# A change to a kernel

A Trainium2 kernel in raw Bass. Each change is traced through the code before it is run; then its result is given, and at the end why.

## The inputs

From the reference program:

~~~python
kernel_name = 'mk_sandwich_d2_jaxref_r8_e8e8c6'
~~~

The reference program's inputs, by name, type and shape:

~~~text
L0_attn_x: float32 [4, 512, 256]
L0_attn_W_in: float32 [1156, 256]
L0_attn_conv_w: float32 [640, 4]
L0_attn_conv_b: float32 [640]
L0_attn_A_log: float32 [4]
L0_attn_dt_bias: float32 [4]
L0_attn_D: float32 [4]
L0_attn_W_out: float32 [256, 512]
L0_ffn_W1: float32 [1024, 256]
L0_ffn_W2: float32 [256, 1024]
L0_ffn_W3: float32 [1024, 256]
L1_attn_memory: float32 [256, 128]
L1_attn_Wq: float32 [1024, 256]
L1_attn_Wk: float32 [1024, 128]
L1_attn_Wv: float32 [1024, 128]
L1_attn_Wo: float32 [256, 1024]
L1_attn_log_beta: float32 [8]
L1_attn_g_state: float32 [256]
L1_attn_b_state: float32 [256]
L1_attn_g_mem: float32 [128]
L1_attn_b_mem: float32 [128]
L1_ffn_ln1_w: float32 [256]
L1_ffn_ln2_w: float32 [256]
L1_ffn_kv_d_w: float32 [256, 64]
L1_ffn_q_d_w: float32 [256, 64]
L1_ffn_k_u_w: float32 [64, 128]
L1_ffn_v_u_w: float32 [64, 256]
L1_ffn_q_u_w: float32 [64, 128]
L1_ffn_rope_k_w: float32 [256, 128]
L1_ffn_rope_q_w: float32 [64, 128]
L1_ffn_o_w: float32 [256, 256]
L1_ffn_sh_gate: float32 [256, 128]
L1_ffn_sh_up: float32 [256, 128]
L1_ffn_sh_down: float32 [128, 256]
L1_ffn_r_gate: float32 [7, 256, 128]
L1_ffn_r_up: float32 [7, 256, 128]
L1_ffn_r_down: float32 [7, 128, 256]
L1_ffn_router_w: float32 [256, 7]
L1_ffn_router_b: float32 [7]
~~~

## The kernel

This version passes the check below. Parts that the changes do not touch are left out, as marked.

~~~python
from contextlib import ExitStack
import itertools
import numpy as np
import concourse.bass as bass
from concourse import mybir
F32 = mybir.dt.float32
BF16 = mybir.dt.bfloat16
ALU = mybir.AluOpType
ACT = mybir.ActivationFunctionType
AX = mybir.AxisListType
P = 128
B, S, D = 4, 512, 256
TPB = S // P
TILES = B * TPB
KD = D // P
# ... lines 16 to 19 left out
HID = 1024
HT = HID // P
NHM, NMEM, MD = 8, 256, 128
KN = NMEM // P
STEPS = 3
NHA, HDA, LAT = 16, 16, 64
NG = 4
NEXP, NR, INTER = 8, 7, 128
# ... lines 28 to 30 left out
VEC = {}
# ... lines 32 to 38 left out
def at(i, per, n):
    return i * per + n
# ... lines 41 to 57 left out
def ssm_block(nc, T, dram):
    X, ident, tri, vec, w_in, w_out = (T[n] for n in ("X", "ident", "tri", "vec", "w_in", "w_out"))
    col = lambda name: vec[:, VEC[name][0]:VEC[name][1]]
    sems = []
    with ExitStack() as ctx:
        def sb(name, shape, dt=F32):
            return ctx.enter_context(nc.sbuf_tensor(name, shape, dt))
        def sem(name):
            sems.append(nc.alloc_semaphore(name=name))
            return sems[-1]
        bank = [ctx.enter_context(nc.psum_tensor(f"m_bank{i}", [P, 512], F32)) for i in range(8)]
# ... lines 69 to 152 left out
        def _(dve):
# ... lines 154 to 208 left out
            def chunks(b, more):
# ... lines 210 to 245 left out
                def chunk_stats(t):
                    dve.wait_ge(o_done, at(b, TPB, t + 1))
                    norm_stats(dve, bank[7][:, 0:D], ostats[:], omv[:]).then_inc(omv_ready, 1)
# ... lines 249 to 348 left out
        def _(act):
            act.wait_ge(T["s_small"], 16 * len(LOAD_SMALL))
            act.activation(neg_a[:], col("A_log"), ACT.Exp).then_inc(a_ready, 1)
# ... lines 352 to 372 left out
            def chunks(b, more):
                def chunk_inputs(t):
# ... lines 375 to 378 left out
                    act.activation(xt[:, t % 2, :], bank[2][:], ACT.Copy).then_inc(xt_ready, 1)
# ... lines 380 to 389 left out
                def chunk_columns(t):
# ... lines 391 to 393 left out
                    act.activation(yzT[:], bank[6][:], ACT.Copy).then_inc(yzT_ready, 1)
                chunk_inputs(0)
                chunk_inputs(1)
                for t in range(TPB):
                    act.wait_ge(yv_ready, at(b, TPB, t + 1))
                    act.activation(ysq[:], yv[:], ACT.Square, scale=float(DI) ** -0.5, accum_out=ms[:]).then_inc(ms_ready, 1)
# ... lines 400 to 413 left out
        def _(pe):
# ... lines 415 to 421 left out
            def projections(b, first):
# ... lines 423 to 428 left out
                for j in range(CJ):
                    n = P if j < NH0 else DS
                    c0 = DI + j * P if j < NH0 else 2 * DI + (j - NH0) * DS
# ... lines 432 to 517 left out
def ffn_block(nc, T):
    X, ident, w1, w3, fly, had = (T[n] for n in ("X", "ident", "w1", "w3", "fly", "had"))
    with ExitStack() as ctx:
# ... lines 521 to 524 left out
        bank = [ctx.enter_context(nc.psum_tensor(f"f_bank{i}", [P, 512], F32)) for i in range(8)]
# ... lines 526 to 533 left out
        hidden = sb("f_hidden", [P, HT, S])
# ... lines 535 to 545 left out
        GATE, UP, ROWS, OUT = 0, 2, 4, 6
# ... lines 547 to 603 left out
        def _(act):
# ... lines 605 to 608 left out
            def group(g, final):
                for j in range(HT):
# ... lines 611 to 613 left out
                    act.activation(act_gate[:, j % 2, :], bank[GATE + j % 2][:], ACT.Silu).then_inc(gate_ready, 1)
# ... lines 615 to 617 left out
            for j in range(HT // 2):
                act.wait_ge(had_done, j + 1)
                act.activation(w2h[:, 2 * j:2 * j + 2, :], bank[j][:], ACT.Copy,
                               scale=float(HID) ** -0.5).then_inc(w2h_ready, 1)
# ... lines 622 to 664 left out
def memory_weights_block(nc, T):
    memory, wq, wk, wv, wo, ident, vec, G1, G2, G3 = (T[n] for n in (
        "memory", "wq", "wk", "wv", "wo", "ident", "vec", "G1", "G2", "G3"))
    col = lambda name: vec[:, VEC[name][0]:VEC[name][1]]
    with ExitStack() as ctx:
# ... lines 670 to 673 left out
        bank = [ctx.enter_context(nc.psum_tensor(f"w_bank{i}", [P, 512], F32)) for i in range(8)]
# ... lines 675 to 719 left out
        def _(act):
            act.activation(beta[:], col("log_beta"), ACT.Exp).then_inc(beta_ready, 1)
            act.wait_ge(mnT_in_psum, 1)
            act.activation(mnT[:], bank[0][:, 0:NMEM], ACT.Identity, scale=col("g_mem"),
                           bias=col("b_mem")).then_inc(mnT_ready, 1)
            act.wait_ge(half_beta, 1)
            for j in range(NHM // 2):
                act.wait_ge(kv_done, 2 * j + 1)
                for i in range(2):
                    last = act.activation(KT[:, 2 * j + i, :], bank[2 * j][:, i * NMEM:(i + 1) * NMEM], ACT.Copy,
                                          scale=beta[:, 2 * j + i:2 * j + i + 1])
                last.then_inc(kt_ready, 1)
            for n, (G, h) in enumerate(products):
                if n % 2 == 0:
                    act.wait_ge(g_done, n + 1)
                    act.activation(G[:, h, :, :], bank[n % 8][:], ACT.Copy).then_inc(act_out, 1)
# ... lines 736 to 773 left out
        self.first, self.last = self.step == 0, self.step == STEPS - 1
def memory_block(nc, T):
    X, ident, vec, G1, G2, G3 = (T[n] for n in ("X", "ident", "vec", "G1", "G2", "G3"))
    col = lambda name, k: vec[:, VEC[name][0] + k:VEC[name][0] + k + 1]
    with ExitStack() as ctx:
# ... lines 779 to 782 left out
        bank = ctx.enter_context(nc.psum_tensor("r_bank", [P, 8, 512], F32))
        SC, TB, ROWS, OUT = 0, 4, 6, 7
# ... lines 785 to 842 left out
        def _(dve):
# ... lines 844 to 899 left out
            def out_stats(a):
# ... lines 901 to 903 left out
                norm_stats(dve, bank[:, OUT, 0:D], ostats[:], omv[:]).then_inc(ostats_ready, 1)
# ... lines 905 to 1065 left out
        def _(act):
            def tile_columns(a):
# ... lines 1068 to 1073 left out
                for i in range(KD):
                    last = act.activation(xnT[:, a.tile % 2, i, :], bank[:, ROWS, i * P:(i + 1) * P], ACT.Identity,
                                          scale=col("g_state", i), bias=col("b_state", i))
# ... lines 1077 to 1094 left out
            def newton_root(a, k):
# ... lines 1096 to 1098 left out
                act.activation(root[:, a.lane], s2[:, a.lane], ACT.Sqrt, scale=1.0 / NMEM).then_inc(root_ready[k], 1)
# ... lines 1100 to 1140 left out
        def _(pe):
            def tile_transpose(a):
# ... lines 1143 to 1147 left out
                for i in range(KD):
                    last = pe.transpose(bank[:, ROWS, i * P:(i + 1) * P], xn[:, a.tile % 2, i * P:(i + 1) * P], ident[:])
# ... lines 1150 to 1165 left out
            def transpose(a, *pairs):
                if not a.live:
                    return
                for p in pairs:
                    if a.m * NPAIR + p >= 2:
                        pe.wait_ge(wT_ready, of_unit(a, NPAIR, p - 1))
                    for _ in range(WARM[p]):
                        pe.matmul(bank[:, TB + p % 2, 0:NMEM], ident[:], G1[:, 0, 0, :], start=True, stop=True)
                    pe.wait_ge(dve_weights, of_unit(a, len(DVE_HEADS), sum(h <= 2 * p + 1 for h in DVE_HEADS)))
                    if any(h // 2 == p for h in ACT_HEADS):
                        pe.wait_ge(act_weights, of_unit(a, len(ACT_HEADS), sum(h <= 2 * p + 1 for h in ACT_HEADS)))
                    for i in range(4):
                        h, piece = 2 * p + i // KN, i % KN
                        last = pe.transpose(bank[:, TB + p % 2, i * P:(i + 1) * P], u[a.lane][:, h, piece * P:(piece + 1) * P],
                                            ident[:])
                    last.then_inc(wT_in_psum, 1)
            def output(a, *pairs):
                if not (a.live and a.last):
                    return
                for p in pairs:
# ... lines 1186 to 1188 left out
                    for i in range(4):
                        h, piece = 2 * p + i // KN, i % KN
                        last = pe.matmul(bank[:, OUT, 0:D], wT[:, a.lane, h, piece, :], G3[:, h, piece, :],
                                         start=h == 0 and piece == 0, stop=h == NHM - 1 and piece == KN - 1)
# ... lines 1193 to 1204 left out
def experts_block(nc, T, out):
    X, ident, vec = T["X"], T["ident"], T["vec"]
    kvq_d, k_pe, q_pe, q_rot, rk_pe, rk_rot = (T[n] for n in ("kvq_d", "k_pe", "q_pe", "q_rot", "rk_pe", "rk_rot"))
    cos_t, sin_t, v_u, o_w = (T[n] for n in ("cos_t", "sin_t", "v_u", "o_w"))
    router, before = T["router"], T["before"]
    gate, up, down = T["gate"], T["up"], T["down"]
    col = lambda name, k: vec[:, VEC[name][0] + k:VEC[name][0] + k + 1]
    HA = HDA + 1
    SLOT = 32
    LOOKS = [[(3, 0)], [(2, 0), (0, 3 * P)], [(1, 0)]]
    NL = 4 * len(LOOKS)
    TURNS = [(3, 0), (3, 1), (3, 2), (3, 3), (2, 0), (2, 1), (2, 2), (0, 0), (1, 0), (1, 1)]
    NT = len(TURNS)
    TURNED = (4, 8, 10)
    SEEN = (4, 4, 4, 4, 8, 8, 8, 8, 12, 12)
    P_AT = [4 * P + 3 * P, 8 * P, 4 * P, 0]
# ... lines 1221 to 1246 stand in the diff
            return ctx.enter_context(nc.sbuf_tensor(name, shape, dt))
        def sem(name):
# ... lines 1249 to 1255 stand in the diff
        rstd = sb("e_rstd", [P, TPB])
        var = sb("e_var", [P, TPB])
        rms = sb("e_rms", [P, TPB])
        omv = sb("e_omv", [P, TPB, 2])
        orstd = sb("e_orstd", [P, TPB])
        x0 = sb("e_x0", [P, TPB, D])
        h_rows = [sb(f"e_h_rows{i}", [P, TPB, D]) for i in range(2)]
        xr = sb("e_xr", [P, TPB, D])
        xT = sb("e_xT", [P, KD, S])
        hT = sb("e_hT", [P, KD, S])
        lat = sb("e_lat", [P, S])
        part_a = sb("e_part_a", [P, 2, S])
        part_b = sb("e_part_b", [P, 2, S])
        KT = sb("e_KT", [P, NG // 2, S])
        QT = sb("e_QT", [P, NG, S])
        V = sb("e_V", [P, TPB, NHA, SLOT])
        NM = sb("e_NM", [P, TPB, 4])
        seen = sb("e_seen", [P, 4, S])
        rows_p = sb("e_rows_p", [P, 4, P_COLS])
        turned = T["mem_arena"][:, 0:4 * P_COLS]
        PT = []
        for kb, c0 in enumerate((0, 16 * P, 28 * P, 36 * P)):
            PT.append(turned[:, c0:c0 + 4 * (TPB - kb) * P].rearrange("p (j q) -> p j q", j=4))
        OT = sb("e_OT", [P, S])
        den = sb("e_den", [P, TPB, 4, 1])
        AO = sb("e_AO", [P, TPB, D])
        AOT = sb("e_AOT", [P, KD, S])
        act_gate = sb("e_act_gate", [P, 2, S])
        squares = act_gate[:].rearrange("p a (t d) -> p (a t) d", d=D)
        hidden = AOT
        ms = sb("e_ms", [P, TPB])
        r3 = sb("e_r3", [P, TPB])
        logits = sb("e_logits", [P, TPB, NR])
        expl = sb("e_expl", [P, TPB, NR])
        prob = sb("e_prob", [P, TPB, NR])
        above = sb("e_above", [P, TPB, NR, NR])
        tie = sb("e_tie", [P, TPB, NR, NR])
        rank = sb("e_rank", [P, TPB, NR])
        w = sb("e_w", [P, TPB, NR])
        wsum = sb("e_wsum", [P, TPB, 1])
        names = ("zeros", "stats", "rms", "xr", "xT_in_psum", "xT", "lat_done", "lat", "a_done", "b_done", "parts", "kq",
                 "v_done", "v", "look", "take", "exp", "tr", "copied", "pv_done", "ot", "o_rows", "ao", "aot_in_psum", "aot",
                 "proj_done", "h", "ms", "r3", "hn", "hT_in_psum", "hT", "logits_done", "logits", "expl", "gate_done",
                 "up_done", "act_gate", "gated", "hidden", "down_done", "acc", "ostats", "orstd", "x_out")
        R = {n: sem("e_" + n) for n in names}
# ... lines 1301 to 1312 stand in the diff
        def _(dve):
            dve.wait_ge(T["s_moe"], 16 * len(LOAD_MOE))
            def row_stats(b):
                for t in range(TPB):
                    dve.bn_stats(stats[:, t, :], X[:, b * TPB + t, :])
                dve.drain()
# ... lines 1319 to 1321 left out
            def rms_rows(b):
                dve.wait_ge(R["rms"], b + 1)
                if b == 1:
                    dve.wait_ge(R["xT_in_psum"], 1)
                elif b:
                    dve.wait_ge(R["hT_in_psum"], b - 1)
                for t in range(TPB):
                    last = dve.tensor_scalar(xr[:, t, :], X[:, b * TPB + t, :], mv[:, t, 0:1], rms[:, t:t + 1],
                                             ALU.subtract, ALU.mult)
                last.then_inc(R["xr"], 1)
            def normed_rows(b):
                for t in range(TPB):
                    dve.tensor_scalar(x0[:, t, :], X[:, b * TPB + t, :], mv[:, t, 0:1], rstd[:, t:t + 1], ALU.subtract,
# ... lines 1335 to 1341 stand in the diff
                dve.scalar_tensor_tensor(part_a[:, n % 2, :], a_bank, scale, cos_t[:], ALU.mult, ALU.mult)
                dve.wait_ge(R["b_done"], at(b, NP, n + 1))
                dve.scalar_tensor_tensor(part_b[:, n % 2, :], b_bank, scale, sin_t[:], ALU.mult,
                                         ALU.mult).then_inc(R["parts"], 1)
            def take(a, g, *ns):
                for n in ns:
                    L = seq(a, g) * NL + n
                    dve.wait_ge(R["look"], L + 1)
                    if L >= 4:
                        dve.wait_ge(R["exp"], L - 3)
                    j = n % 4
# ... lines 1353 to 1365 stand in the diff
                dve.tensor_tensor(heads[:, :, :, g % 2, :], o[:, :, :, 0:HDA], den[:].to_broadcast([P, TPB, 4, HDA]),
                                  ALU.mult).then_inc(R["ao"], 1)
# ... lines 1368 to 1374 stand in the diff
                dve.tensor_scalar(expl[:], expl[:], 1.0, None, ALU.add)
                dve.drain()
                dve.reciprocal(prob[:], expl[:])
                dve.drain()
                p_j = prob[:].unsqueeze(2).to_broadcast([P, TPB, NR, NR])
                p_e = prob[:].unsqueeze(3).to_broadcast([P, TPB, NR, NR])
# ... lines 1381 to 1383 left out
                dve.tensor_tensor(tie[:], tie[:], before[:, :, 0:NR].unsqueeze(1).to_broadcast([P, TPB, NR, NR]),
# ... lines 1385 to 1396 left out
                dve.scalar_tensor_tensor(w[:], w[:], 1.0 / 16.0, wsum[:].to_broadcast([P, TPB, NR]), ALU.mult, ALU.mult)
                dve.drain()
            def gated(b, e):
                dve.wait_ge(R["act_gate"], at(b, NEXP, e + 1))
                dve.scalar_tensor_tensor(act_gate[:, e % 2, :], act_gate[:, e % 2, :], 1.0, bank[gate_bank(b, e)], ALU.add,
                                         ALU.mult).then_inc(R["gated"], 1)
            def hide(b, e):
                dve.wait_ge(R["up_done"], at(b, NEXP, e + 1))
                dve.wait_ge(R["gated"], at(b, NEXP, e + 1))
                dve.tensor_tensor(hidden[:, e % 2, :], bank[up_bank(b, e)], act_gate[:, e % 2, :],
                                  ALU.mult).then_inc(R["hidden"], 1)
            def combine(b, e, half):
                dve.wait_ge(R["down_done"], at(b, NEXP * 2, e * 2 + half + 1))
                for t in (2 * half, 2 * half + 1):
                    share = 1.0 / 16.0 if e == 0 else w[:, t, e - 1:e]
                    last = dve.scalar_tensor_tensor(h_rows[b % 2][:, t, :], bank[down_bank(b, half)][:, t % 2 * D:(t % 2 + 1) * D],
                                                    share, h_rows[b % 2][:, t, :], ALU.mult, ALU.add)
                last.then_inc(R["acc"], 1)
            def out_stats(b):
                dve.wait_ge(R["acc"], at(b, NEXP * 2, NEXP * 2))
# ... lines 1417 to 1432 left out
            def middle(b):
                more = b + 1 < B
                if b >= 0:
                    for t in range(TPB):
                        if t % 2 == 0:
                            dve.wait_ge(R["proj_done"], at(b, 2, t // 2 + 1))
                        dve.tensor_tensor(h_rows[b % 2][:, t, :], x0[:, t, :], bank[2 + t // 2][:, t % 2 * D:(t % 2 + 1) * D],
# ... lines 1440 to 1442 left out
                    if more:
                        dve.wait_ge(R["xT_in_psum"], b + 2)
# ... lines 1445 to 1459 left out
            def overlap(b):
                a, work = b + 1, b >= 0
                for g in range(NG):
                    e0, e1 = 2 * g, 2 * g + 1
                    take(a, g, 0, 1)
                    if work and g:
                        combine(b, e0 - 2, 1)
# ... lines 1467 to 1493 stand in the diff
                        rms_rows(a + 1)
                if work:
                    combine(b, 6, 1)
                    combine(b, 7, 0)
                divide(a, NG - 1)
                if work:
                    combine(b, 7, 1)
            def experts(b):
                for e in range(NEXP):
                    gated(b, e)
                    if e == 0:
                        choose(b)
                    if e:
                        combine(b, e - 1, 0)
                    hide(b, e)
                    if e:
                        combine(b, e - 1, 1)
                    if e == 1:
                        out_rows(b - 1)
                combine(b, NEXP - 1, 0)
                combine(b, NEXP - 1, 1)
# ... lines 1515 to 1530 left out
        def _(pool):
# ... lines 1532 to 1548 left out
            def add_parts(b):
                for n, (kind, g) in enumerate(PARTS):
                    pool.wait_ge(R["parts"], at(b, NP, n + 1))
                    pool.tensor_tensor((QT if kind == "q" else KT)[:, g, :], part_a[:, n % 2, :], part_b[:, n % 2, :],
                                       ALU.add).then_inc(R["kq"], 1)
# ... lines 1554 to 1566 left out
            pool.memset(V[:], 0.0)
            pool.memset(ms[:], 0.0)
            pool.drain()
            pool.memset(V[:, :, :, HDA:HA], 1.0).then_inc(R["zeros"], 1)
# ... lines 1571 to 1578 left out
            inner_norm(B - 1)
            out_norm(B - 2)
            out_norm(B - 1)
        @block.scalar
        def _(act):
# ... lines 1584 to 1590 stand in the diff
                act.activation(lat[:], bank[4], ACT.Copy).then_inc(R["lat"], 1)
            def values(b):
                if b == 0:
                    act.wait_ge(R["zeros"], 1)
                for n in range(2):
# ... lines 1596 to 1602 stand in the diff
                for n in range(2):
                    act.wait_ge(R["aot_in_psum"], at(b, 2, n + 1))
                    for t in (2 * n, 2 * n + 1):
                        last = act.activation(AOT[:, :, t * P:(t + 1) * P],
                                              bank[n][:, t % 2 * D:(t % 2 + 1) * D].rearrange("p (k q) -> p k q", k=KD),
                                              ACT.Copy)
                    last.then_inc(R["aot"], 1)
            def mean_squares(b):
                for t in range(TPB):
                    act.wait_ge(R["h"], at(b, TPB, t + 1))
                    act.activation(squares[:, t, :], h_rows[b % 2][:, t, :], ACT.Square, scale=float(D) ** -0.5,
                                   accum_out=ms[:, t:t + 1]).then_inc(R["ms"], 1)
            def route(b):
                act.wait_ge(R["hT_in_psum"], b + 1)
                for k in range(KD):
                    last = act.activation(hT[:, k, :], bank[2 + k], ACT.Copy, scale=col("ln2_w", k))
                last.then_inc(R["hT"], 1)
                act.wait_ge(R["logits"], b + 1)
                act.activation(expl[:], logits[:], ACT.Exp, scale=-1.0).then_inc(R["expl"], 1)
            def weigh(a, g, *ns):
                for n in ns:
                    L = seq(a, g) * NL + n
                    act.wait_ge(R["take"], L + 1)
                    if seq(a, g):
                        act.wait_ge(R["tr"], (seq(a, g) - 1) * NT + TURNED[n // 4])
                    j = n % 4
                    for i, c0 in LOOKS[n // 4]:
                        width = (i + 1) * P
                        last = act.activation(rows_p[:, j, P_AT[i]:P_AT[i] + width], seen[:, j, c0:c0 + width], ACT.Exp,
                                              scale=-1.0, bias=NM[:, i, j:j + 1])
                    last.then_inc(R["exp"], 1)
            def keep(a, g, *rs):
                for r in rs:
                    i, kb = TURNS[r]
                    act.wait_ge(R["tr"], seq(a, g) * NT + r + 1)
# ... lines 1638 to 1650 stand in the diff
                    act.wait_ge(R["hidden"], at(b, NEXP, e - 1))
                act.activation(act_gate[:, e % 2, :], bank[gate_bank(b, e)], ACT.Tanh, scale=0.5).then_inc(R["act_gate"], 1)
            def middle(b):
                more = b + 1 < B
                if more:
# ... lines 1656 to 1661 left out
                    mean_squares(b)
                if more:
                    values(b + 1)
                if b >= 0:
                    route(b)
# ... lines 1667 to 1694 stand in the diff
                middle(b)
                overlap(b)
            middle(B - 1)
            for e in range(NEXP):
                open_gate(B - 1, e)
        @block.tensor
        def _(pe):
            pe.wait_ge(T["s_moe"], 16 * len(LOAD_MOE))
            pe.wait_ge(T["s_exp"], 16 * len(LOAD_EXP))
            def keep_clock(o, count):
                for _ in range(count):
                    pe.matmul(o[:, 0:2 * P], ident[:], cos_t[:, 0:2 * P], start=True, stop=True)
            def to_columns(first):
                for k in range(KD):
                    for t in range(TPB):
                        last = pe.transpose(bank[first + k][:, t * P:(t + 1) * P], xr[:, t, k * P:(k + 1) * P], ident[:])
# ... lines 1711 to 1717 stand in the diff
                    last = pe.matmul(bank[4], kvq_d[:, k, :], xT[:, k, :], start=k == 0, stop=k == KD - 1)
                last.then_inc(R["lat_done"], 1)
            def values(b):
# ... lines 1721 to 1733 stand in the diff
                    pe.wait_ge(R["acc"], (b - 1) * NEXP * 2)
                if kind == "k":
                    pe.matmul(a_bank, k_pe[:, gs], lat[:], start=True, stop=False)
                    for k in range(KD):
                        last = pe.matmul(a_bank, rk_pe[:, k, gs], xT[:, k, :], start=False, stop=k == KD - 1)
                    last.then_inc(R["a_done"], 1)
                    for k in range(KD):
                        last = pe.matmul(b_bank, rk_rot[:, k, gs], xT[:, k, :], start=k == 0, stop=k == KD - 1)
                else:
                    pe.matmul(a_bank, q_pe[:, gs], lat[:], start=True, stop=True).then_inc(R["a_done"], 1)
                    last = pe.matmul(b_bank, q_rot[:, gs], lat[:], start=True, stop=True)
                last.then_inc(R["b_done"], 1)
            def attended(b):
                pe.wait_ge(R["ao"], seq(b, NG))
                for n in range(2):
                    for t in (2 * n, 2 * n + 1):
                        for k in range(KD):
                            c0 = (t % 2 * KD + k) * P
                            last = pe.transpose(bank[n][:, c0:c0 + P], AO[:, t, k * P:(k + 1) * P], ident[:])
                    last.then_inc(R["aot_in_psum"], 1)
            def project(b):
                for n in range(2):
                    pe.wait_ge(R["aot"], at(b, 2, n + 1))
                    for t in (2 * n, 2 * n + 1):
                        for k in range(KD):
                            last = pe.matmul(bank[2 + n][:, t % 2 * D:(t % 2 + 1) * D], AOT[:, k, t * P:(t + 1) * P],
                                             o_w[:, k, :], start=k == 0, stop=k == KD - 1)
                    last.then_inc(R["proj_done"], 1)
            def route(b):
                pe.wait_ge(R["hT"], b + 1)
                if b + 1 < B:
# ... lines 1765 to 1771 stand in the diff
                more = b + 1 < B
                if more:
                    columns(b + 1)
                if b >= 0:
                    attended(b)
# ... lines 1777 to 1780 left out
                if more:
                    values(b + 1)
                    keys_or_queries(b + 1, 0)
                    keys_or_queries(b + 1, 1)
                if b >= 0:
                    pe.wait_ge(R["hn"], b + 1)
                    to_columns(2).then_inc(R["hT_in_psum"], 1)
                if more:
                    keys_or_queries(b + 1, 2)
                    keys_or_queries(b + 1, 3)
                if b >= 0:
                    route(b)
# ... lines 1793 to 1811 stand in the diff
                    pe.wait_ge(R[name], value)
            def turn(a, g, *rs):
                for r in rs:
# ... lines 1815 to 1854 stand in the diff
                if k:
                    last.then_inc(R["up_done"], 1)
# ... lines 1857 to 1866 stand in the diff
                last.then_inc(R["down_done"], 1)
            def piece(b, g, k):
                e0, e1 = 2 * g, 2 * g + 1
                if b < 0:
                    keep_clock(bank[GATE], 1)
                elif k < 2:
                    gate_half(b, e0, k)
                elif k < 4:
                    up_half(b, e0, k - 2)
                elif k < 6:
                    if g:
                        down_half(b, e0 - 1, k - 4)
                elif k < 8:
                    gate_half(b, e1, k - 6)
                elif k < 10:
                    up_half(b, e1, k - 8)
                else:
# ... lines 1884 to 1899 stand in the diff
                    piece(b, g, 2)
# ... lines 1901 to 1925 stand in the diff
                if work:
                    down_half(b, 7, 0)
                weigh(a, NG - 1)
                if work:
                    down_half(b, 7, 1)
                values_to_rows(a, NG - 1)
            def experts(b):
                for e in range(NEXP):
# ... lines 1934 to 1940 left out
                down_half(b, NEXP - 1, 0)
                down_half(b, NEXP - 1, 1)
# ... lines 1943 to 1947 left out
LOAD_SMALL = ("vec", "ident", "tri")
# ... lines 1949 to 1951 left out
LOAD_MOE = ("kvq_d", "k_pe", "q_pe", "q_rot", "rk_pe", "rk_rot", "cos_t", "sin_t", "v_u", "o_w",
            "router", "before", "mask_q")
LOAD_EXP = ("gate", "up", "down")
def program(nc, dram, shapes, out, upto=4):
# ... lines 1956 to 1959 left out
    with ExitStack() as keep:
        for name in ("s_x", "s_xs", "s_small", "s_ssm", "s_ffn", "s_mem", "s_moe", "s_exp", "s_out"):
            T[name] = keep.enter_context(nc.semaphore(name))
        T["X"] = keep.enter_context(nc.sbuf_tensor("X", [P, TILES, D], F32))
        for name in ("half_neg", "eps", "eps_ssm"):
            T[name] = keep.enter_context(nc.sbuf_tensor(name, [P, 2 * NHM], F32))
        place(keep, ("vec", "ident", "tri") + LOAD_MOE)
        widths = [int(np.prod(shapes[name][1:])) for name in LOAD_MEM]
        T["mem_arena"] = keep.enter_context(nc.sbuf_tensor("mem_arena", [P, sum(widths)], F32))
        for name, at0, width in zip(LOAD_MEM, itertools.accumulate(widths, initial=0), widths):
            view = T["mem_arena"][:, at0:at0 + width]
            T[name] = view.rearrange("p (a b) -> p a b", a=shapes[name][1]) if len(shapes[name]) == 3 else view
        with ExitStack() as layer0:
            place(layer0, ("w_in", "w_out") + LOAD_FFN)
            T["fly"] = layer0.enter_context(nc.sbuf_tensor("fly", [P, HT, D], F32))
# ... lines 1975 to 1979 left out
        place(keep, LOAD_EXP)
# ... lines 1981 to 2002 left out
def rows(a, parts=P):
    return np.ascontiguousarray(a.reshape(-1, parts, a.shape[-1]).transpose(1, 0, 2))
def shape_constants():
    f = np.float32
    ident = np.eye(P, dtype=f)
# ... lines 2008 to 2011 left out
    rd = HDA // 2
# ... lines 2013 to 2017 left out
    for o in range(0, P, HDA):
        cos_t[o:o + rd] = 1.0
        cos_t[o + rd:o + rd + 4] = cos
        cos_t[o + rd + 4:o + HDA] = cos
        sin_t[o + rd:o + rd + 4] = -sin
        sin_t[o + rd + 4:o + HDA] = sin
    before = np.zeros((P, NR, NEXP), f)
    for e in range(NR):
# ... lines 2026 to 2028 left out
    return {"ident": ident, "tri": tri, "had": had, "cos_t": cos_t, "sin_t": sin_t,
            "before": before, "mask_q": mask_q}
def lay_out(i):
# ... lines 2032 to 2034 left out
    out["x"] = np.ascontiguousarray(g("L0_attn_x").reshape(TILES, P, D).transpose(1, 0, 2))
# ... lines 2036 to 2043 left out
    for j in range(CJ):
        c0, n = (j * P, P) if j < NH0 else (DI + (j - NH0) * DS, DS)
        vec[0:n, VEC["conv_w"][0] + j * DCONV:VEC["conv_w"][0] + (j + 1) * DCONV] = cw[c0:c0 + n]
        vec[0:n, VEC["conv_b"][0] + j] = cb[c0:c0 + n]
    put("log_beta", rep(g("L1_attn_log_beta")))
    for name, key in (("g_state", "L1_attn_g_state"), ("b_state", "L1_attn_b_state"), ("ln1_w", "L1_ffn_ln1_w"),
# ... lines 2050 to 2053 left out
    out["w_in"] = rows(g("L0_attn_W_in").T)
    out["w_out"] = rows(g("L0_attn_W_out").T)
    out["w1"] = rows(g("L0_ffn_W1").T)
    out["w3"] = rows(g("L0_ffn_W3").T)
    out["w2"] = rows(g("L0_ffn_W2").T)
    out["memory"] = rows(g("L1_attn_memory"))
# ... lines 2060 to 2113 left out
~~~

## The check

Each version is built for the chip and then run in the instruction-level simulator with its race detector on. The run must end, and the outputs must be finite and agree with the reference within bounds. A version can fail by a data race, a semaphore race, a deadlock, NaN or inf, wrong values, a read of memory that it has not written, or a refusal by the build. The simulator fills memory that was never written with NaN and refuses most reads of bytes that still belong to an earlier tile.

## Change 1, to the kernel above

~~~diff
--- before.py
+++ after.py
@@ -1221,26 +1221,28 @@
     P_COLS = 10 * P
     PARTS = [("k", 0), ("q", 0), ("q", 1), ("k", 1), ("q", 2), ("q", 3)]
     NP = len(PARTS)
-    t_users, t_use, t_bank, o_bank = [], {}, {}, {}
-    def t_turn(a, g, r):
-        t_use[a, g, r], t_bank[a, g, r] = len(t_users), len(t_users) % 2
-        t_users.append(("copied", (a * NG + g) * NT + r + 1))
+    t_users, t_use = [], {}
+    def t_take(a, g, r, name, count):
+        t_use[a, g, r] = len(t_users)
+        t_users.append((name, count))
+    def t_turns(a, g, *rs):
+        for r in rs:
+            t_take(a, g, r, "copied", (a * NG + g) * NT + r + 1)
+    def t_values(a, g):
+        t_take(a, g, "values", "ot", a * NG + g + 1)
     def t_rows(a, g):
-        t_use[a, g, NT], o_bank[a, g] = len(t_users), len(t_users) % 2
-        t_users.append(("ao", a * NG + g + 1))
+        t_take(a, g, "rows", "ao", a * NG + g + 1)
     for a in range(B):
         for g in range(NG):
             if g:
-                t_turn(a, g - 1, 8)
-                t_turn(a, g - 1, 9)
-            for r in range(4):
-                t_turn(a, g, r)
+                t_turns(a, g - 1, 8, 9)
+                t_values(a, g - 1)
+            t_turns(a, g, 0, 1, 2, 3)
             if g:
                 t_rows(a, g - 1)
-            for r in range(4, 8):
-                t_turn(a, g, r)
-        t_turn(a, NG - 1, 8)
-        t_turn(a, NG - 1, 9)
+            t_turns(a, g, 4, 5, 6, 7)
+        t_turns(a, NG - 1, 8, 9)
+        t_values(a, NG - 1)
         t_rows(a, NG - 1)
     with ExitStack() as ctx:
         def sb(name, shape, dt=F32):
@@ -1249,7 +1251,7 @@
             return ctx.enter_context(nc.semaphore(name))
         banks = ctx.enter_context(nc.psum_tensor("e_banks", [P, 8, 512], F32))
         bank = [banks[:, i, :] for i in range(8)]
-        LOOK, TURN, VALUES, GATE, UP, DOWN = 0, 2, 4, 5, 6, 7
+        LOOK, TURN, GATE, UP = 0, 4, 6, 7
         stats = sb("e_stats", [P, TPB, 6])
         ostats = sb("e_ostats", [P, TPB, 6])
         mv = sb("e_mv", [P, TPB, 2])
@@ -1301,12 +1303,16 @@
         block = ctx.enter_context(nc.Block())
         def seq(a, g):
             return a * NG + g
+        def t_bank(a, g, r):
+            return TURN + t_use[a, g, r] % 2
+        def part_banks(n):
+            return (UP, GATE) if n % 2 == 0 else (0, 1)
         def gate_bank(b, e):
             return GATE if b + 1 < B or e % 2 == 0 else 0
         def up_bank(b, e):
             return UP if b + 1 < B or e % 2 == 0 else 1
         def down_bank(b, half):
-            return DOWN if b + 1 < B or half == 0 else VALUES
+            return (GATE, UP)[half] if b + 1 < B else 2 + half
         def heads_of(g):
             return [8 * (g // 2) + 2 * j + g % 2 for j in range(4)]
         @block.vector
@@ -1335,7 +1341,7 @@
                                       ALU.mult)
             def rope(b, n):
                 scale = 1.0 if PARTS[n][0] == "k" else float(HDA) ** -0.5
-                a_bank, b_bank = (bank[7], bank[4]) if n % 2 == 0 else (bank[0], bank[1])
+                a_bank, b_bank = (bank[i] for i in part_banks(n))
                 dve.wait_ge(R["a_done"], at(b, NP, n + 1))
                 if b * NP + n >= 2:
                     dve.wait_ge(R["kq"], at(b, NP, n - 1))
@@ -1353,13 +1359,13 @@
                     for i, c0 in LOOKS[n // 4]:
                         width = (i + 1) * P
                         last = dve.tensor_tensor_reduce(out=seen[:, j, c0:c0 + width],
-                                                        in0=bank[LOOK + n % 2][:, c0:c0 + width],
+                                                        in0=bank[LOOK + j][:, c0:c0 + width],
                                                         in1=T["mask_q"][:, S - width:], scale=-1.0, scalar=-MASKED,
                                                         op0=ALU.add, op1=ALU.min, accum_out=NM[:, i, j:j + 1])
                     last.then_inc(R["take"], 1)
             def divide(a, g):
                 dve.wait_ge(R["o_rows"], seq(a, g) + 1)
-                o = bank[TURN + o_bank[a, g]].rearrange("p (i j c) -> p i j c", i=TPB, j=4)
+                o = bank[t_bank(a, g, "rows")].rearrange("p (i j c) -> p i j c", i=TPB, j=4)
                 dve.reciprocal(den[:], o[:, :, :, HDA:HA])
                 dve.drain()
                 heads = AO[:, :, g // 2 * P:(g // 2 + 1) * P].rearrange("p i (j r c) -> p i j r c", j=4, r=2)
@@ -1368,7 +1374,7 @@
             def route(b):
                 dve.wait_ge(R["logits_done"], b + 1)
                 rb = vec[:, VEC["router_b"][0]:VEC["router_b"][1]]
-                dve.tensor_tensor(logits[:], bank[UP][:, 0:TPB * NR].rearrange("p (t e) -> p t e", e=NR),
+                dve.tensor_tensor(logits[:], bank[5][:, 0:TPB * NR].rearrange("p (t e) -> p t e", e=NR),
                                   rb.unsqueeze(1).to_broadcast([P, TPB, NR]), ALU.add).then_inc(R["logits"], 1)
             def choose(b):
                 dve.wait_ge(R["expl"], b + 1)
@@ -1467,27 +1473,25 @@
                     take(a, g, 2, 3)
                     if work:
                         gated(b, e0)
+                        hide(b, e0)
                     take(a, g, 4, 5)
-                    if work:
-                        hide(b, e0)
-                        if g:
-                            combine(b, e0 - 1, 0)
+                    if work and g:
+                        combine(b, e0 - 1, 0)
                     take(a, g, 6, 7)
                     if work and g:
                         combine(b, e0 - 1, 1)
                     if g:
                         divide(a, g - 1)
+                    if work:
+                        gated(b, e1)
+                    take(a, g, 8, 9, 10, 11)
+                    if work:
+                        hide(b, e1)
+                        combine(b, e0, 0)
                     if work and g == 0:
                         choose(b)
                     if work and b and g == 2:
                         out_rows(b - 1)
-                    take(a, g, 8, 9)
-                    if work:
-                        gated(b, e1)
-                    take(a, g, 10, 11)
-                    if work:
-                        hide(b, e1)
-                        combine(b, e0, 0)
                     if g == 1 and a + 1 < B:
                         row_stats(a + 1)
                     if g == 3 and a + 1 < B:
@@ -1584,7 +1588,7 @@
             def columns(b):
                 act.wait_ge(R["xT_in_psum"], b + 1)
                 for k in range(KD):
-                    last = act.activation(xT[:, k, :], bank[5 + k], ACT.Copy, scale=col("ln1_w", k))
+                    last = act.activation(xT[:, k, :], bank[4 + k], ACT.Copy, scale=col("ln1_w", k))
                 last.then_inc(R["xT"], 1)
             def latent(b):
                 act.wait_ge(R["lat_done"], b + 1)
@@ -1596,7 +1600,7 @@
                     act.wait_ge(R["v_done"], at(b, 2, n + 1))
                     for t in range(2):
                         last = act.activation(V[:, 2 * n + t, :, 0:HDA],
-                                              bank[5 + n][:, t * D:(t + 1) * D].rearrange("p (h c) -> p h c", c=HDA),
+                                              bank[4 + n][:, t * D:(t + 1) * D].rearrange("p (h c) -> p h c", c=HDA),
                                               ACT.Copy)
                     last.then_inc(R["v"], 1)
             def attended(b):
@@ -1638,13 +1642,13 @@
                     if seq(a, g):
                         act.wait_ge(R["pv_done"], seq(a, g))
                     act.activation(PT[kb][:, :, (i - kb) * P:(i - kb + 1) * P],
-                                   bank[TURN + t_bank[a, g, r]].rearrange("p (j q) -> p j q", j=4),
+                                   bank[t_bank(a, g, r)].rearrange("p (j q) -> p j q", j=4),
                                    ACT.Copy).then_inc(R["copied"], 1)
             def attention_out(a, g):
                 act.wait_ge(R["pv_done"], seq(a, g) + 1)
                 if seq(a, g):
                     act.wait_ge(R["o_rows"], seq(a, g))
-                act.activation(OT[:], bank[VALUES], ACT.Copy).then_inc(R["ot"], 1)
+                act.activation(OT[:], bank[t_bank(a, g, "values")], ACT.Copy).then_inc(R["ot"], 1)
             def open_gate(b, e):
                 act.wait_ge(R["gate_done"], at(b, NEXP, e + 1))
                 if e >= 2:
@@ -1667,28 +1671,35 @@
             def overlap(b):
                 a, work = b + 1, b >= 0
                 for g in range(NG):
+                    weigh(a, g, 0)
                     if g:
                         keep(a, g - 1, 8)
-                    weigh(a, g, 0, 1)
+                    weigh(a, g, 1)
                     if g:
                         keep(a, g - 1, 9)
-                    weigh(a, g, 2, 3)
+                    weigh(a, g, 2)
                     if work:
                         open_gate(b, 2 * g)
+                    weigh(a, g, 3)
                     if g:
                         attention_out(a, g - 1)
-                    keep(a, g, 0, 1)
-                    weigh(a, g, 4, 5)
-                    keep(a, g, 2)
-                    weigh(a, g, 6, 7)
-                    keep(a, g, 3)
-                    keep(a, g, 4, 5)
-                    weigh(a, g, 8, 9)
+                    keep(a, g, 0)
+                    weigh(a, g, 4)
+                    keep(a, g, 1)
+                    weigh(a, g, 5)
+                    keep(a, g, 2, 3)
+                    weigh(a, g, 6)
                     if work:
                         open_gate(b, 2 * g + 1)
+                    weigh(a, g, 7)
+                    keep(a, g, 4)
+                    weigh(a, g, 8)
+                    keep(a, g, 5)
+                    weigh(a, g, 9)
                     keep(a, g, 6)
-                    weigh(a, g, 10, 11)
+                    weigh(a, g, 10)
                     keep(a, g, 7)
+                    weigh(a, g, 11)
                 keep(a, NG - 1, 8, 9)
                 attention_out(a, NG - 1)
             for b in range(-1, B - 1):
@@ -1711,7 +1722,7 @@
                 return last
             def columns(b):
                 pe.wait_ge(R["xr"], b + 1)
-                to_columns(5).then_inc(R["xT_in_psum"], 1)
+                to_columns(4).then_inc(R["xT_in_psum"], 1)
             def latents(b):
                 pe.wait_ge(R["xT"], b + 1)
                 for k in range(KD):
@@ -1721,13 +1732,13 @@
                 pe.wait_ge(R["lat"], b + 1)
                 for n in range(2):
                     for t in (2 * n, 2 * n + 1):
-                        last = pe.matmul(bank[5 + n][:, t % 2 * D:(t % 2 + 1) * D], lat[:, t * P:(t + 1) * P], v_u[:],
+                        last = pe.matmul(bank[4 + n][:, t % 2 * D:(t % 2 + 1) * D], lat[:, t * P:(t + 1) * P], v_u[:],
                                          start=True, stop=True)
                     last.then_inc(R["v_done"], 1)
             def keys_or_queries(b, n):
                 kind, g = PARTS[n]
                 gs = slice(g * P, (g + 1) * P)
-                a_bank, b_bank = (bank[7], bank[4]) if n % 2 == 0 else (bank[0], bank[1])
+                a_bank, b_bank = (bank[i] for i in part_banks(n))
                 if n >= 2:
                     pe.wait_ge(R["parts"], at(b, NP, n - 1))
                 elif n == 0 and b >= 2:
@@ -1765,7 +1776,7 @@
                     pe.wait_ge(R["v"], at(b + 1, 2, 2))
                 for t in range(TPB):
                     for k in range(KD):
-                        last = pe.matmul(bank[UP][:, t * NR:(t + 1) * NR], hT[:, k, t * P:(t + 1) * P], router[:, k, :],
+                        last = pe.matmul(bank[5][:, t * NR:(t + 1) * NR], hT[:, k, t * P:(t + 1) * P], router[:, k, :],
                                          start=k == 0, stop=k == KD - 1)
                 last.then_inc(R["logits_done"], 1)
             def middle(b):
@@ -1793,19 +1804,19 @@
                 if more:
                     keys_or_queries(b + 1, 4)
                     keys_or_queries(b + 1, 5)
-            def look(a, g, *ns):
-                for n in ns:
-                    L = seq(a, g) * NL + n
-                    if g == 0 and n == 0:
-                        pe.wait_ge(R["kq"], (a + 1) * NP)
-                    elif L >= 2:
-                        pe.wait_ge(R["take"], L - 1)
-                    j = n % 4
-                    hp = slice(SLOT * j, SLOT * (j + 1))
-                    for i, c0 in LOOKS[n // 4]:
-                        last = pe.matmul(bank[LOOK + n % 2][:, c0:c0 + (i + 1) * P], QT[hp, g, i * P:(i + 1) * P],
+            def look(a, g, part):
+                L = seq(a, g) * NL + 4 * part
+                if g == 0 and part == 0:
+                    pe.wait_ge(R["kq"], (a + 1) * NP)
+                else:
+                    pe.wait_ge(R["take"], L)
+                for i, c0 in LOOKS[part]:
+                    for j in range(4):
+                        hp = slice(SLOT * j, SLOT * (j + 1))
+                        last = pe.matmul(bank[LOOK + j][:, c0:c0 + (i + 1) * P], QT[hp, g, i * P:(i + 1) * P],
                                          KT[hp, g // 2, 0:(i + 1) * P], start=True, stop=True)
-                    last.then_inc(R["look"], 1)
+                        if (i, c0) == LOOKS[part][-1]:
+                            last.then_inc(R["look"], 1)
             def t_free(use):
                 if use >= 2:
                     name, value = t_users[use - 2]
@@ -1815,40 +1826,41 @@
                     i, kb = TURNS[r]
                     pe.wait_ge(R["exp"], seq(a, g) * NL + SEEN[r])
                     t_free(t_use[a, g, r])
+                    o = bank[t_bank(a, g, r)]
                     for j in range(4):
-                        last = pe.transpose(bank[TURN + t_bank[a, g, r]][:, j * P:(j + 1) * P],
-                                            rows_p[:, j, P_AT[i] + kb * P:P_AT[i] + (kb + 1) * P], ident[:])
+                        last = pe.transpose(o[:, j * P:(j + 1) * P], rows_p[:, j, P_AT[i] + kb * P:P_AT[i] + (kb + 1) * P], ident[:])
                     last.then_inc(R["tr"], 1)
             def weigh(a, g):
                 pe.wait_ge(R["copied"], (seq(a, g) + 1) * NT)
-                if seq(a, g):
-                    pe.wait_ge(R["ot"], seq(a, g))
-                if g == 0:
-                    pe.wait_ge(R["v"], at(a, 2, 2))
+                t_free(t_use[a, g, "values"])
+                o = bank[t_bank(a, g, "values")]
                 for kb in range(TPB):
                     for j, head in enumerate(heads_of(g)):
-                        last = pe.matmul(bank[VALUES][SLOT * j:SLOT * (j + 1), kb * P:], V[:, kb, head, :], PT[kb][:, j, :],
+                        last = pe.matmul(o[SLOT * j:SLOT * (j + 1), kb * P:], V[:, kb, head, :], PT[kb][:, j, :],
                                          start=kb == 0, stop=kb == TPB - 1)
                 last.then_inc(R["pv_done"], 1)
             def values_to_rows(a, g):
                 pe.wait_ge(R["ot"], seq(a, g) + 1)
-                t_free(t_use[a, g, NT])
+                t_free(t_use[a, g, "rows"])
+                o = bank[t_bank(a, g, "rows")]
                 for i in range(TPB):
-                    last = pe.transpose(bank[TURN + o_bank[a, g]][:, i * P:(i + 1) * P], OT[:, i * P:(i + 1) * P], ident[:])
+                    last = pe.transpose(o[:, i * P:(i + 1) * P], OT[:, i * P:(i + 1) * P], ident[:])
                 last.then_inc(R["o_rows"], 1)
             def gate_half(b, e, k):
-                if k == 0 and b + 1 < B and e:
-                    pe.wait_ge(R["gated"], at(b, NEXP, e))
-                elif k == 0 and b + 1 == B and e >= 2:
+                if k == 0 and b + 1 < B and e >= 2:
+                    pe.wait_ge(R["acc"], at(b, NEXP * 2, 2 * (e - 2) + 1))
+                elif k == 0 and b + 1 < B and e:
+                    pe.wait_ge(R["gated"], at(b, NEXP, 1))
+                elif k == 0 and e >= 2:
                     pe.wait_ge(R["gated"], at(b, NEXP, e - 1))
                 last = pe.matmul(bank[gate_bank(b, e)], gate[:, e, k, :], hT[:, k, :], start=k == 0, stop=k == KD - 1)
                 if k:
                     last.then_inc(R["gate_done"], 1)
             def up_half(b, e, k):
-                if k == 0 and e == 0:
-                    pe.wait_ge(R["logits"], b + 1)
-                elif k == 0 and b + 1 < B:
-                    pe.wait_ge(R["hidden"], at(b, NEXP, e))
+                if k == 0 and b + 1 < B and e >= 2:
+                    pe.wait_ge(R["acc"], at(b, NEXP * 2, 2 * (e - 2) + 2))
+                elif k == 0 and b + 1 < B and e:
+                    pe.wait_ge(R["hidden"], at(b, NEXP, 1))
                 elif k == 0 and e >= 2:
                     pe.wait_ge(R["hidden"], at(b, NEXP, e - 1))
                 last = pe.matmul(bank[up_bank(b, e)], up[:, e, k, :], hT[:, k, :], start=k == 0, stop=k == KD - 1)
@@ -1857,10 +1869,10 @@
             def down_half(b, e, half):
                 pe.wait_ge(R["hidden"], at(b, NEXP, e + 1))
                 n = e * 2 + half
-                if b + 1 < B and b * NEXP * 2 + n:
-                    pe.wait_ge(R["acc"], at(b, NEXP * 2, n))
-                elif b + 1 == B and n >= 2:
+                if b + 1 < B and e + 1 == NEXP or b + 1 == B and e:
                     pe.wait_ge(R["acc"], at(b, NEXP * 2, n - 1))
+                elif b + 1 < B:
+                    pe.wait_ge(R["hidden" if half else "gated"], at(b, NEXP, e + 2))
                 for t in (2 * half, 2 * half + 1):
                     last = pe.matmul(bank[down_bank(b, half)][:, t % 2 * D:(t % 2 + 1) * D],
                                      hidden[:, e % 2, t * P:(t + 1) * P], down[:, e, :], start=True, stop=True)
@@ -1884,16 +1896,13 @@
                     down_half(b, e0, 0)
             def overlap(b):
                 a, work = b + 1, b >= 0
-                if not work:
-                    pe.wait_ge(R["v"], 2)
                 for g in range(NG):
-                    look(a, g, 0, 1)
+                    look(a, g, 0)
                     if work and g:
                         down_half(b, 2 * g - 2, 1)
                     piece(b, g, 0)
                     if g:
                         turn(a, g - 1, 8)
-                    look(a, g, 2, 3)
                     piece(b, g, 1)
                     if g:
                         turn(a, g - 1, 9)
@@ -1901,25 +1910,23 @@
                     if g:
                         weigh(a, g - 1)
                     piece(b, g, 3)
-                    look(a, g, 4, 5)
+                    look(a, g, 1)
                     piece(b, g, 4)
                     turn(a, g, 0, 1)
-                    look(a, g, 6, 7)
                     piece(b, g, 5)
                     turn(a, g, 2)
                     piece(b, g, 6)
                     turn(a, g, 3)
+                    piece(b, g, 7)
                     if g:
                         values_to_rows(a, g - 1)
-                    look(a, g, 8, 9)
-                    piece(b, g, 7)
+                    look(a, g, 2)
+                    piece(b, g, 8)
                     turn(a, g, 4, 5)
-                    look(a, g, 10, 11)
-                    piece(b, g, 8)
+                    piece(b, g, 9)
                     turn(a, g, 6)
-                    piece(b, g, 9)
+                    piece(b, g, 10)
                     turn(a, g, 7)
-                    piece(b, g, 10)
                 if work:
                     down_half(b, 6, 1)
                 turn(a, NG - 1, 8, 9)
~~~

### Trace

1. Hunks in order.
   - The turn bookkeeping becomes one use list covering turns, "values" and "rows".
   - The constants become LOOK 0 to 3, TURN 4 and 5, GATE 6, UP 7. VALUES and DOWN go.
   - part_banks gives (7,6) for even parts and (0,1) for odd. down_bank gives 6/7, or 2/3 in the last batch.
   - `take` reads bank j, `divide` reads the "rows" bank, and DVE `route` reads bank 5.
   - DVE overlap: `hide`, `gated`, `choose` and `take` are reordered.
   - ACT: columns and values read banks 4 and 5, `keep` and `attention_out` use t_bank, and the overlap is interleaved more finely.
   - PE: columns and values write 4 and 5, route writes 5, and `look` handles four heads per part.
   - PE: the "v" and "ot" waits leave `weigh`, the "v" wait leaves overlap, "logits" leaves `up_half`, and gate/up/down get new waits.

2. Does the use list match PE order? For group g the list has turns 8 and 9 of g-1, values g-1, turns 0 to 3, rows g-1, then turns 4 to 7. PE overlap issues turn 8, turn 9, `weigh(a, g - 1)`, turns 0,1,2,3, `values_to_rows(a, g - 1)`, turns 4,5,6,7. These agree. One batch has 40 turns + 4 values + 4 rows = 48 uses, so parity restarts at bank 4 each batch. The last four uses are 44 (turn 8), 45 (turn 9), 46 (values, bank 4) and 47 (rows, bank 5).

3. Are look banks guarded? Part 0 of the first group waits kq 6. Part 1 waits take 4 and part 2 waits take 8. Group 1 part 0 waits take 12. Each wait covers all four readers of the previous part. `if (i, c0) == LOOKS[part][-1]` gives one look increment per head in head order, and for part 1 that is the (0, 3P) entry, after both of that head's matmuls. The wait of `take` on `L + 1` holds.

4. Can overlap(-1) deadlock? In g=0, DVE takes 0 to 3, ACT weighs 0 to 3 and keeps turn 0. PE has already issued look part 1 on take 4, so weigh 4 can run before keep 1. Turn 3 needs copied 2, which follows weigh 4. Look part 2 needs take 8, which needs only exp 4. Turns 4 and 5 need exp 8. In g=1, weigh 0 needs take 13 and tr 4; keep 8 needs turn 8, issued on exp 12. `weigh(0,0)` on PE needs copied 10, and ACT reaches keep 9 after weigh 1. `divide(0,0)` stands after take 6,7, and PE issues `values_to_rows` before look part 2, whose take 20 is already met. No cycle appears.

5. Is the removed `pe.wait_ge(R["v"], 2)` missed? ACT reads banks 4 and 5 in values(0). The first turn into bank 4 waits exp 4, incremented by ACTIVATEs queued after those copies, and the Trainium skill's TensorE page calls the ACT queue strict FIFO. V itself is reached through copied 10. The pool's ones in V rest on "zeros", awaited by ACT. Covered.

6. New batch-work banks. `up_half(b, 0, 0)` writes bank 7 without "logits". Logits now sit in bank 5, and bank 7's rope reader is covered by kq in the preceding look. Bank 5 is next written by turn 1, after an exp that follows ACT's wait on logits. `down_half(b, e, 0)` into bank 6 waits gated e+2, the reader of gate e+1; half 1 into bank 7 waits hidden e+2. Gate e, e≥2, waits acc 2(e-2)+1, the combine of half 0 of e-2, and DVE's combine comes in time: combine(e0,0) follows hide(e1). For e0=2, up waits acc 2, made by combine(b,0,1) after take 0,1 of g=1. For expert 7 the wait is acc n-1: 14 for half 0 and 15 for half 1, the combines of half 1 of e=6 and half 0 of e=7. Half 0's old content in bank 6 is gate 7, whose reader gated 8 precedes hidden 8, awaited first; half 1 in bank 7 likewise follows hidden 8.

7. The last batch uses down banks 2 and 3. These held hT columns, read by ACT before R["hT"], on which PE route waits; reuse waits acc n-1. Gate and up banks 0 and 1 follow aot and hT. These hold.

8. Columns now write 4 and 5, so who last read those banks? In middle(0), PE begins with `columns(b + 1)`: `pe.wait_ge(R["xr"], b + 1)` with b=1, so xr 2, then `to_columns(4)`. Just before it on PE is `values_to_rows(a, NG - 1)` of overlap(-1), writing use 47, bank 5. The reader of bank 5 is DVE `divide(0, 3)`, which waits o_rows 4 and reads the bank in `dve.reciprocal(den[:], o[:, :, :, HDA:HA])`, then after a drain in the `tensor_tensor` that increments "ao".

9. Does xr 2 imply divide is finished? DVE overlap at g=3 runs `rms_rows(a + 1)` inside the loop, which increments xr to 2. Only after the loop does it reach `divide(a, NG - 1)`. Therefore xr 2 is posted before divide starts, and rms_rows needs nothing from it: its waits are rms 2 and xT_in_psum 1. Could the use list protect it? `to_columns` calls no t_free. Could attended's `pe.wait_ge(R["ao"], seq(b, NG))` protect it? That stands after columns in PE's middle. The ot wait in `values_to_rows` covers bank 4 (the values bank), not bank 5.

10. Timing of that pair: PE issues four transposes to bank 4 and then four to bank 5 (k=1), with no wait on "ao". DVE wakes on o_rows 4 and makes two passes over bank 5, all 512 columns in the second. Nothing orders transpose writes against either read. The PSUM page demands that bank × quadrant be semaphore-guarded between two engines, and a same-bank overlap is a collision. Before the change columns wrote banks 5 and 6 while rows sat in 2 or 3, so the xr wait did not need to cover it. The same pair recurs in middle(1) and middle(2), again with use 47 in bank 5. PE's outer loop is left out, but the printed ACT loop has middle then overlap, and middle(b) needs overlap(b-1) before it.

11. Weighing: look, down, gate and use-list changes close. The unordered pair in step 9 exists on every schedule and is the first fault met, at the transition from overlap(-1) to middle(0). Wrong AO values could follow, but the race detector should meet the pair first. The forecast is a data race on PSUM bank 5 between the column transposes and `divide`.

Verdict before the run: it fails with a data race (chance of passing: 5 in 100).

### Result

The version failed with a data race.

~~~text
PsumBankConflict: PSUM bank conflict (core 0): DVE READ(e_banks) and the earlier PE WRITE(e_banks) both use PSUM bank 5, partitions 0-31, and nothing orders them: the earlier instruction is PE instruction #3338 and engine DVE is only synchronized with PE instructions through #3330.
Prior Instruction I-18753 :  PE Matmult out=[dt.float32@e_banks_set+2944:[[4096, 128], [1, 128]]] in=[dt.float32@ident_set:[[128, 128], [1, 128]], dt.float32@e_xr_set+896:[[1024, 128], [1, 128]]] start_tensor_calc=True stop_tensor_calc=True is_transpose=True tile_size=(128, 128) tile_position=(0, 0)  update:S[e_xT_in_psum]++1
Current Instruction I-15490 : DVE Reciprocal wait:S[e_o_rows]>=4 out=[dt.float32@e_den_set:[[16, 128], [1, 16]]] in=[dt.float32@e_banks_set+2576:[[4096, 128], [32, 16]]] 
~~~

## Trying a fix

Step 9 found this: the Prior line's +2944 is the last column transpose (k=1, t=3) in bank 5, and the Current line's Reciprocal at +2576 is `divide(0, 3)`, waiting for e_o_rows 4. `columns` must wait for the matching "ao" count, as `attended` does too late.

~~~diff
--- before.py
+++ after.py
@@ -1723,4 +1723,6 @@
             def columns(b):
                 pe.wait_ge(R["xr"], b + 1)
+                if b:
+                    pe.wait_ge(R["ao"], seq(b, 0))
                 to_columns(4).then_inc(R["xT_in_psum"], 1)
             def latents(b):
~~~

For batches 1 to 3 the wait asks for 4, 8 and 12 divides, the last of which reads bank 5. PE has already issued the transposes and last down products that DVE needs to reach that divide, so no cycle appears; `attended` asks the same count next. Batch 0 has no earlier divide and skips the wait. The remaining risk is a second bank conflict hidden behind the first, perhaps resting on left-out lines. Chance of passing: 89 in 100.

The patched version passed the check.

The pass confirms the ordering diagnosis and that no second fault was hidden in the simulated run; the patched version was not run on a chip. The wait cures the fault and keeps the new bank plan. It gives up the overlap of the column transposes with the last `divide`; those into bank 4 wait too, though only bank 5 needs it.

## Why change 1 failed

The deciding rule is the Trainium skill's, on its PSUM page: accesses of two engines are to be guarded by bank × quadrant. Before the change, different banks for columns and rows protected these lines, so `pe.wait_ge(R["xr"], b + 1)` needed only to cover the data in `xr`. A chip could be harmed: overlapping accesses raise `PSUM_COLLISION` and corrupt reads, and the transposes could overwrite rows before the divide (not run).

The trace in hindsight. The forecast before the first run was right. Steps 8 and 9 decided it, naming the pair and the missing order; the failing run confirms the pair, and the patched version, which adds that order, passes.

Step 6 is false at "14 for half 0 and 15 for half 1": n is 14 and 15, so `n - 1` gives 13 and 14 within the batch, the combines of half 0 and half 1 of expert 6, not "half 1 of e=6 and half 0 of e=7". The step is also false at "Half 0's old content in bank 6 is gate 7" and at "likewise", which gives half 1 in bank 7 the same ground (it does follow hidden 8, but that is not what frees the bank): `down_half(b, 6, 0)` and `down_half(b, 6, 1)` write banks 6 and 7 before expert 7's halves do, and DVE issues both combines of expert 6 after `hide(b, e1)`, so hidden 8 does not cover them. The closure survives through the waits on acc 13 and 14, which are those two combines.

Step 10 is false at "all 512 columns in the second": `o[:, :, :, 0:HDA]` reads 4·4·16 = 256 columns.

The pass supports the conclusions of steps 2 to 7 as far as a simulator can. Step 10's order of middle and overlap on PE leaned on left-out lines.

To carry over. When PSUM banks are reassigned, take each writer, those outside the use list included, find the last accesses that other engines make to the same bank and quadrant, and check that a wait at or before the writer in its own queue is met only once those accesses are complete, whether directly or through other engines.
